# A change to a kernel

A Trainium2 kernel in raw Bass. Each change is traced through the code before it is run; then its result is given, and at the end why.

## The inputs

From the reference program:

~~~python
kernel_name = 'mk_xattn_seq_d4_seqx_r8_5d1ffe'
~~~

The reference program's inputs, by name, type and shape:

~~~text
x: float32 [64, 64, 256]
ctx_2048: float32 [64, 64, 256]
mask_BxS2_bf1: bool [64, 64]
L0_xattn_Wn: float32 [64, 64]
L0_xattn_bn: float32 [64]
L0_xattn_Wm: float32 [64, 64]
L0_xattn_bm: float32 [64]
L0_xattn_Wl: float32 [64, 64]
L0_xattn_bl: float32 [64]
L0_xattn_Wo: float32 [64, 64]
L0_xattn_bo: float32 [64]
L1_xattn_Wq: float32 [256, 256]
L1_xattn_Wk: float32 [256, 256]
L1_xattn_Wv: float32 [256, 256]
L1_xattn_Wo: float32 [256, 256]
L1_xattn_ln_gamma: float32 [256]
L1_xattn_ln_beta: float32 [256]
L1_xattn_gate: float32 [1]
L2_xattn_Wq: float32 [256, 256]
L2_xattn_Wk: float32 [256, 256]
L2_xattn_Wv: float32 [256, 256]
L2_xattn_Wo: float32 [256, 256]
L2_xattn_ln_gamma: float32 [256]
L2_xattn_ln_beta: float32 [256]
L2_xattn_gate: float32 [1]
L3_xattn_w_q: float32 [256, 256]
L3_xattn_w_k: float32 [256, 256]
L3_xattn_w_v: float32 [256, 256]
L3_xattn_w_o: float32 [256, 256]
L3_xattn_alpha: float32 []
~~~

## The kernel

This version passes the check below. Parts that the changes do not touch are left out, as marked.

~~~python
from contextlib import ExitStack
import concourse.bass as bass
from concourse import mybir
F32 = mybir.dt.float32
F32R = mybir.dt.float32r
U8 = mybir.dt.uint8
ALU = mybir.AluOpType
ACT = mybir.ActivationFunctionType
AX_X = mybir.AxisListType.X
P = 128
B, C, D = 64, 64, 256
NH, HD = 16, 16
GB = 8
NG = B // GB
NP = GB // 2
TOK = GB * C
HALF = TOK // 2
NK = D // P
NJ = NH // 2
EPS = 1e-5
VW = HD + 1
V0W = C + 1
NS = 3 + 2 * NK + 3
def group_order(front):
    def p(name, i):
        return [("P", name, i)]
    def at(kind, l, *i):
        return [(kind, l, n) for n in i]
    def S(l, i):
        return at("S", l, i) if l or front else []
    def X(l, i):
        return at("X", l, i) if l or front else []
    def T(l, i):
        return at("T", l, i) if l or front else []
# ... lines 35 to 38 left out
    def f(name, i):
        return nxt(("P", name, i))
    def H(n):
        return [("H", n)]
    def L(n):
        return [("L", n)]
    def copied(name, i):
        return [("E", name, i)]
# ... lines 47 to 58 stand in the diff
    o += T(0, 3) + S(0, 6) + S(0, 7) + A(0, 0) + A(0, 1) + A(0, 2) + X(0, 4) + X(0, 5) + A(0, 3) + X(0, 6) + S(3, 0)
    o += p("O2", 1) + X(0, 7) + T(0, 4) + T(0, 5) + T(0, 6) + T(0, 7) + X(3, 0) + p("XN", 0) + f("K1", 0) + S(3, 1) + T(3, 0)
    o += A(0, 4) + A(0, 5) + A(0, 6) + X(3, 1) + A(0, 7) + p("PV", 0) + T(3, 1) + p("XN", 1) + f("K1", 1)
# ... lines 62 to 66 left out
    def p(*names):
        return [("P", n, 0) for n in names]
    def f(name, i):
        return [("P", name, i)]
# ... lines 71 to 81 left out
def build(nc, x, ctx_in, mask, w, cst, out):
    ORDER = group_order(True)
    LAST_ORDER = group_order(False)
    PROLOGUE = prologue_order()
# ... lines 86 to 99 left out
    BANK_LAST, NTH_LAST, _ = fills_of(LAST_ORDER)
    BANK_PRO, NTH_PRO, PRO_FILLS = fills_of(PROLOGUE)
    def slots_of(order):
        units = [s for s in order if s[0] == "T" and (s[1] == 0 and s[2] % 2 == 0 or s[1] in (1, 2))]
        return {(l, i // 2 if l == 0 else i): n % 2 for n, (_, l, i) in enumerate(units)}
# ... lines 105 to 110 stand in the diff
        f = step + (c,)
        if g is None:
            return BANK_PRO[f], NTH_PRO[f]
# ... lines 114 to 117 left out
    with ExitStack() as stack:
        def sb(name, shape, dt=F32):
            return stack.enter_context(nc.sbuf_tensor(name, shape, dt))
        def pair_of(name, shape):
            return sb(name + "_hi", shape, F32R), sb(name + "_lo", shape, F32R)
        def sem(name):
            return stack.enter_context(nc.semaphore(name))
        def bank(name):
            return stack.enter_context(nc.psum_tensor(name, [P, 512], F32))
        const = sb("const", [P, 2 * P + 6])
# ... lines 128 to 142 stand in the diff
        o_bias = sb("o_bias", [P, 2, NK])
        gate_in = sb("gate_in", [3, 1])
        scale_row = sb("scale_row", [NS, P])
        scale_col = sb("scale_col", [P, NS])
        w0_cols = scale_col[:, 3 + 2 * NK:NS]
        gates, gamma = scale_col[:, 0:3], scale_col[:, 3:3 + 2 * NK].rearrange("p (l k) -> p l k", l=2)
        tgates = sb("tgates", [P, 2])
# ... lines 150 to 156 stand in the diff
        x_raw = sb("x_raw", [P, NP, D])
        c_raw = sb("c_raw", [P, NP, D])
        mrow_u8 = sb("mrow_u8", [P, NP, P], U8)
        stats = sb("stats", [P, 2 * NP, 6])
# ... lines 161 to 169 left out
        xT = sb("xT", [P, NK, TOK])
        cT = pair_of("cT", [P, NK, TOK])
        nT = pair_of("nT", [P, NK, TOK])
        mn = pair_of("mn", [P, NP, D])
# ... lines 174 to 183 stand in the diff
        kv_product = scratch[:, 2:10].rearrange("p a b -> p (a b)").rearrange("p (n m h) -> p n m h", n=4, m=NK)
# ... lines 185 to 201 stand in the diff
        probs3T = scratch[:, 10:12]
# ... lines 203 to 209 stand in the diff
        def half_of(t, h):
            return t[:].rearrange("f k (p q c) -> f q k p c", p=NP, q=2)[:, h]
        def batch_of(i):
# ... lines 213 to 215 left out
        full, freed = [sem(f"full{i}") for i in range(8)], [sem(f"freed{i}") for i in range(8)]
        bo_loaded, w0_bias_loaded = sem("bo_loaded"), sem("w0_bias_loaded")
        w0_loaded, w3_loaded, w1_loaded, w2_loaded = sem("w0_loaded"), sem("w3_loaded"), sem("w1_loaded"), sem("w2_loaded")
        const_loaded, mask_loaded, beta_loaded = sem("const_loaded"), sem("mask_loaded"), sem("beta_loaded")
        gates_loaded, gates_spread, gamma_loaded = sem("gates_loaded"), sem("gates_spread"), sem("gamma_loaded")
        group_loaded = sem("group_loaded")
        cleared, w0_ready = sem("cleared"), sem("w0_ready")
        mask_ready, mix_col_ready, mask_sum_ready = sem("mask_ready"), sem("mix_col_ready"), sem("mask_sum_ready")
# ... lines 224 to 237 stand in the diff
        attn_hi, sums_ready, stored = sem("attn_hi"), sem("sums_ready"), sem("stored")
        result_free = sem("result_free")
        x_g = x.rearrange("(g p h) c d -> g (h c) p d", p=NP, h=2)
        c_g = ctx_in.rearrange("(g p h) c d -> g (h c) p d", p=NP, h=2)
# ... lines 242 to 247 left out
        def _(sp):
            def hold(signal, n):
                sp.wait_ge(signal, n)
                sp.sem_inc(sp_held, 1)
            def load_group(g):
                sp.dma_start(x_raw[:], x_g[g]).then_inc(group_loaded, 16)
                sp.dma_start(c_raw[:], c_g[g]).then_inc(group_loaded, 16)
                sp.dma_start(mrow_u8[:].rearrange("r p k -> r (p k)"),
                             m_g[g].unsqueeze(0).broadcast_to([P, TOK])).then_inc(group_loaded, 16)
            def prefetch(g):
                for f in FRONT[:12]:
                    bk, n = fill(g, f, False)
# ... lines 260 to 263 left out
            def store(g, last):
                for q in range(2):
                    bk, n = fill(g, ("P", "PV", q), last)
                    hold(freed[bk], released(bk, n))
                    sp.dma_start(y_g[g, q], result[:, 2 * q:2 * q + 2, :]).then_inc(stored, 16)
                sp.wait_ge(stored, 32 * g + 32)
                sp.sem_inc(result_free, 1)
            sp.dma_start(const[:], cst).then_inc(const_loaded, 16)
            for i, n in enumerate(("Wn", "Wm", "Wo", "Wl")):
                sp.dma_start(w0_raw[:, i, :], w[f"L0_xattn_{n}"].unsqueeze(0).broadcast_to([2, C, C])).then_inc(w0_loaded, 16)
# ... lines 274 to 292 left out
        def _(pe):
# ... lines 294 to 315 left out
            def wait_banks(g, last, filling, consumed=(), front=()):
                at = None if g is None else 0
                need = {}
                for f, before in ([(filling, 1)] if filling else []) + [(f, 0) for f in consumed]:
                    bk, n = fill(at, f[:3], last, *f[3:])
                    need[bk] = max(need.get(bk, 0), released(bk, n - before))
                for f in front:
                    bk, n = fill(at, f, False)
# ... lines 324 to 326 left out
            def start_fill(g, step, last, c=0, consumed=(), front=()):
                wait_banks(g, last, step + (c,), consumed, front)
                bk, _ = fill(g, step, last, c)
                return psum[bk], full[bk]
            def fronts(*names):
                return [("P", name, i) for name in names for i in range(2)]
            def front_halves(g, name, banks, signals):
# ... lines 334 to 339 left out
                for n in range(NK * NP):
                    k, p = n // NP, n % NP
                    for h in range(2):
                        rows = slice(C * h, C * h + C)
                        to = banks[h][:, C * n:C * n + C]
# ... lines 345 to 350 left out
            def proj_step(g, step, last):
# ... lines 352 to 361 left out
                o, signal = start_fill(g, step, last, consumed=used, front=fronts("nT") if name in ("V1", "K2", "V2") and i == 0 else ())
                if name in ("xT", "cT", "nT", "Mn", "Mm"):
                    o2, signal2 = start_fill(g, ("P", name, 1), last)
# ... lines 365 to 371 left out
                if name in ("Mn", "Mm"):
                    src, wi = (x_norm, 0) if name == "Mn" else (c_norm, 1)
# ... lines 374 to 379 left out
                    for n in range(2):
                        for c in range(2):
                            for to, done, rows in ((o, signal, slice(0, C)), (o2, signal2, slice(C, 2 * C))):
                                mm_ = pe.matmul(to[C * c:C * c + C, D * n:D * n + D], w0T[rows, wi, rows], src[rows, 2 * n + c, :],
                                                start=True, stop=True)
                                if n == 1 and c == 1:
                                    mm_.then_inc(done, 1)
# ... lines 387 to 395 left out
                elif name in ("V1", "V2", "V3"):
                    l = int(name[1])
                    for q in range(2):
                        mm_ = tokens_by_features(o[:, D * q:D * q + D], nT if l < 3 else cT, f"v{l}", 2 * i + q)
                elif name in ("Q1", "Q2"):
                    l = int(name[1])
                    pe.wait_ge(state_split, 4 * g + (2 * l - 1 + i))
# ... lines 403 to 412 stand in the diff
                    for q in range(2):
                        p = 2 * i + q
                        for k in range(NK):
                            mm_ = pe.transpose(o[:, D * q + P * k:D * q + P * k + P], state[:, k, P * p:P * p + P], ident)
# ... lines 417 to 420 left out
                mm_.then_inc(signal, 1)
            def weight_step(step):
                name = step[1]
                used = {"W0": ["W0T"], "MS": ["MT"], "VW3": ["Wo3T"]}.get(name, [])
                o, signal = start_fill(None, step, False, consumed=[("P", n, 0) for n in used])
                if name == "MT":
                    pe.wait_ge(const_loaded, 16)
# ... lines 428 to 459 left out
                elif name in ("VB1", "VB2"):
                    l = int(name[2])
                    pe.wait_ge(bias_step, 2 * l)
                    for m in range(NK):
                        mm_ = pe.transpose(o[:, P * m:P * m + P], v_bias_wide[:, l - 1, m, :], ident)
                else:
# ... lines 466 to 495 stand in the diff
                            for to, done, rows in halves:
                                mm_ = pe.matmul(to[:, D * u:D * u + D], mn[a][rows, i // 2, P * u:P * u + P], mm[b][rows, i // 2, :],
                                                start=part == 0, stop=part == 2)
                                if u == 1 and part == 2:
                                    mm_.then_inc(done, 1)
                    return
# ... lines 502 to 515 stand in the diff
                        p = 2 * i + q
                        for k in range(NK):
                            mm_ = pe.matmul(o[:, P * q:P * q + P], state[:, k, P * p:P * p + P], k3T[:, k, P * p:P * p + P],
                                            start=k == 0, stop=k == NK - 1)
                mm_.then_inc(signal, 1)
            def turn_halves(banks, signals, blocks):
                pe.sem_inc(pe_held, 1)
                for n, src in enumerate(blocks):
                    for h in range(2):
                        rows = slice(C * h, C * h + C)
                        mm_ = pe.transpose(banks[h][:, C * n:C * n + C], src[rows], ident[rows, rows])
                        if n == len(blocks) - 1:
                            mm_.then_inc(signals[h], 1)
            def turn_step(g, step, last):
                _, l, i = step
                if l == 0:
                    if i % 2:
                        return
# ... lines 534 to 548 stand in the diff
                    for q in range(2):
                        mm_ = pe.transpose(o[:, P * q:P * q + P], probs3[:, 2 * i + q].rearrange("t b s -> t (b s)"), ident)
                    mm_.then_inc(signal, 1)
            def weighted_step(g, step, last):
# ... lines 553 to 558 left out
                at = 2 * slot(g, l, i if l else i // 2, last)
                first = step if l or i % 2 == 0 else ("A", 0, i - 1)
                if first == step:
                    o, signal = start_fill(g, step, last, consumed=used, front=front)
                else:
                    wait_banks(g, last, None, consumed=used)
                    bk, _ = fill(g, first, last)
                    o, signal = psum[bk], full[bk]
                if l == 0:
                    for u in range(2):
                        cols = slice((2 * (i % 2) + u) * V0W, (2 * (i % 2) + u + 1) * V0W)
                        for s in range(2):
                            for q in range(2):
                                t0 = D * (i % 2) + P * s + C * u
                                mm_ = pe.matmul(o[C * q:C * q + C, cols], probsT[:, at + q, t0:t0 + C], v0[:, batch_of(i), s, :],
                                                start=s == 0, stop=s == 1)
                    if i % 2:
# ... lines 576 to 584 stand in the diff
                    if step[0] == "P":
                        proj_step(g, step, last)
                    elif step[0] == "S":
# ... lines 588 to 592 left out
            for bk in range(8):
                pe.sem_inc(freed[bk], PER[bk])
# ... lines 595 to 609 left out
        def _(act):
            def filled(g, step, last, c=0):
                bk, n = fill(g, step, last, c)
                act.wait_ge(full[bk], n)
                return psum[bk], freed[bk]
            def proj_step(g, step, last):
                _, name, i = step
                if name == "xT":
                    o, free = filled(g, step, last)
                    act.activation(half_of(xT, i), by_pairs(o), ACT.Copy).then_inc(free, 1)
                elif name in ("cT", "nT"):
                    o, _ = filled(g, step, last)
                    act.activation(half_of((cT if name == "cT" else nT)[0], i), by_pairs(o), ACT.Copy).then_inc(ctx_hi, 1)
                elif name in ("Mn", "Mm"):
# ... lines 624 to 627 left out
                    dst, col = (mn, 0) if name == "Mn" else (mm, 1)
                    act.activation(dst[0][:, 2 * i:2 * i + 2, :], o[:].rearrange("c (q t) -> c q t", q=2), ACT.Identity,
                                   bias=w0_cols[:, col:col + 1]).then_inc(m_hi, 1)
                elif name in ("K1", "K2"):
                    o, free = filled(g, step, last)
# ... lines 633 to 639 stand in the diff
                        act.wait_ge(free, released(bk, n))
# ... lines 641 to 650 stand in the diff
                    act.activation(k3T[:, i, :], o[:], ACT.Copy).then_inc(free, 1)
                elif name == "V3":
                    o, free = filled(g, step, last)
# ... lines 654 to 667 stand in the diff
            def state_high(g, n, last):
                if n < 2:
                    act.wait_ge(state_ready, 2 * g + (n + 1))
                else:
                    bk, nth = fill(g, ("P", "O1", n - 2), last)
                    act.wait_ge(freed[bk], released(bk, nth))
# ... lines 674 to 695 stand in the diff
                        rows = slice(C * h, C * h + C)
                        ins = act.activation(probs3[rows, 2 * i:2 * i + 2, h, :],
                                             shifted[rows, i, 0:P].rearrange("t (q k) -> t q k", q=2), ACT.Exp)
                    ins.then_inc(exps, 1)
            def turn_step(g, step, last):
                _, l, i = step
                for c in range(2 if l in (1, 2) else 1):
                    o, free = filled(g, step, last, c)
                    at = 2 * slot(g, l, i // 2 if l == 0 else i, last) + (i % 2 if l == 0 else c) if l < 3 else None
# ... lines 705 to 711 stand in the diff
                        act.activation(probs3T[:, i, :], o[:, 0:D], ACT.Copy).then_inc(free, 1)
            def weight_step(step):
# ... lines 714 to 718 left out
                if name in ("VB1", "VB2"):
                    act.activation(v_bias_row[int(name[2]) - 1], o[:, 0:D], ACT.Copy).then_inc(free, 1)
                elif name == "Wo3T":
                    act.activation(wo3T, v, ACT.Identity, scale=gates[:, 2:3]).then_inc(free, 1)
                elif name == "M3":
                    act.activation(wT["k3"][0][:], v, ACT.Copy, scale=D ** -0.5).then_inc(w_hi, 1)
                elif name == "VW3":
                    act.activation(wT["v3"][0][:], v, ACT.Copy).then_inc(w_hi, 1)
                else:
                    which, l = name[1], int(name[2])
                    if which == "o":
                        act.activation(wT[which + name[2]][0][:], v, ACT.Identity, scale=tgates[:, l - 1:l]).then_inc(w_hi, 1)
                    elif which == "q":
                        act.activation(wT[which + name[2]][0][:], v, ACT.Copy).then_inc(w_hi, 1)
                    else:
                        for k in range(NK):
                            ins = act.activation(wT[which + name[2]][0][:, k, :], v[:, k, :], ACT.Identity,
                                                 scale=gamma[:, l - 1, k:k + 1])
                        ins.then_inc(w_hi, 1)
# ... lines 738 to 749 left out
            def normalise_rows(part):
# ... lines 751 to 753 left out
                src, dst = ((x_raw, x_norm), (c_raw, c_norm))[part]
# ... lines 755 to 760 left out
            def bias_columns(l):
                for n, bias in ((2 * l - 2, k_bias), (2 * l - 1, v_bias)):
                    act.wait_ge(kv_ready, n + 1)
                    for m in range(NK):
# ... lines 765 to 773 stand in the diff
            act.dma_start(mask_u8[:], mask.rearrange("(p h) s -> p (h s)", h=2)).then_inc(mask_loaded, 16)
            for i, n in enumerate(("bn", "bm", "bl")):
                act.dma_start(scale_row[3 + 2 * NK + i:4 + 2 * NK + i, :].rearrange("r (h c) -> r h c", h=2),
                              w[f"L0_xattn_{n}"].unsqueeze(0).unsqueeze(0).broadcast_to([1, 2, C])).then_inc(w0_bias_loaded, 16)
# ... lines 778 to 804 left out
        def _(dve):
            def filled(g, step, last):
                bk, n = fill(g, step, last)
                dve.wait_ge(full[bk], n)
# ... lines 809 to 814 left out
            def proj_step(g, step, last):
# ... lines 816 to 824 left out
                elif name in ("cT", "nT"):
# ... lines 826 to 828 left out
                    dve.wait_ge(ctx_hi, n if g is None else 4 * g + (4 + n))
                    dve.tensor_tensor(half_of(lo, i), by_pairs(o), half_of(hi, i).bitcast(F32), ALU.subtract).then_inc(free, 1)
                elif name in ("Mn", "Mm"):
# ... lines 832 to 834 left out
                    dve.wait_ge(m_hi, n if g is None else 4 * g + (4 + n))
                    each = slice(2 * i, 2 * i + 2)
                    dve.scalar_tensor_tensor(out=lo[:, each, :], in0=o[:].rearrange("c (q t) -> c q t", q=2),
                                             scalar=w0_cols[:, col:col + 1], in1=hi[:, each, :].bitcast(F32), op0=ALU.add,
                                             op1=ALU.subtract).then_inc(free, 1)
# ... lines 840 to 848 stand in the diff
                    l = int(name[1])
                    for k in range(NK):
                        half = slice(HALF * i, HALF * i + HALF)
                        ins = dve.scalar_tensor_tensor(out=state[:, k, half], in0=o[:, HALF * k:HALF * k + HALF],
# ... lines 853 to 855 left out
                elif name == "PV":
# ... lines 857 to 859 left out
                    dve.wait_ge(recip_ready, 10 * g + (9 + i))
# ... lines 861 to 865 left out
            def scores_step(g, step, last):
# ... lines 867 to 871 left out
                elif l < 3:
                    sv = s[:].rearrange("t (j k) -> t j k", k=C)
                    dve.tensor_reduce(negmax[:, i % 2, :], sv, AX_X, ALU.max, negate=True).then_inc(rowmax, 1)
                    if l == 2 or i >= 2:
                        dve.wait_ge(exps, 18 * g + (8 * (l - 1) + i - 1))
                    dve.wait_ge(rowmax, 18 * g + (8 * l - 8 + i + 1))
                    dve.tensor_tensor(shifted[:, i % 2, :].rearrange("t (j k) -> t j k", k=C), sv,
                                      negmax[:, i % 2, :].unsqueeze(2).broadcast_to([P, NJ, C]),
                                      ALU.add).then_inc(free, 1)
                else:
                    sv = s[:, 0:2 * P].rearrange("t (q h k) -> t q h k", q=2, h=2)
                    for h in range(2):
                        rows = slice(C * h, C * h + C)
                        ins = dve.tensor_reduce(negmax[rows, i, 0:2], sv[rows, :, h, :], AX_X, ALU.max, negate=True)
                    ins.then_inc(rowmax, 1)
                    dve.wait_ge(exps, 18 * g + (15 + i))
                    dve.wait_ge(rowmax, 18 * g + (17 + i))
                    for h in range(2):
                        rows = slice(C * h, C * h + C)
# ... lines 891 to 893 left out
            def sums_step(g, i):
                dve.wait_ge(exps, 18 * g + (17 + i))
                dve.reduce_sum(sums3[:, i, :], probs3[:, 2 * i:2 * i + 2].rearrange("t q h k -> t q (h k)"), AX_X).then_inc(sums_ready, 1)
                dve.wait_ge(sums_ready, 2 * g + (i + 1))
                dve.reciprocal(recip3[:, i, :], sums3[:, i, :]).then_inc(recip_ready, 1)
            def weighted_step(g, step, last):
                _, l, i = step
                if l == 0:
# ... lines 902 to 905 left out
                    sums = o[:, 0:4 * V0W].rearrange("t (h u v) -> t h u v", h=2, u=2)
                    rz = recip0[:, p % 2, :].rearrange("t (h u) -> t h u", h=2)
                    dve.reciprocal(rz, sums[:, :, :, C]).then_inc(recip0_ready, 1)
                    dve.wait_ge(recip0_ready, ahead(g, 4) + (p + 1))
                    x_scaled = sums[:, :, :, 0:C]
                    dve.tensor_tensor(x_scaled, x_scaled, rz.unsqueeze(3).broadcast_to([P, 2, 2, C]), ALU.mult).then_inc(scaled, 1)
                    dve.wait_ge(scaled, ahead(g, 4) + (p + 1))
                    into, residual = [t[:].rearrange("f u (n r h c) -> f n h r u c", n=2, r=2, h=2)[:, p % 2, p // 2] for t in (state_in, xT)]
                    dve.tensor_tensor(into, x_scaled, residual, ALU.add).then_inc(free, 1)
                    if p == NP - 1:
                        dve.wait_ge(free, n)
                        dve.sem_inc(state_ready, 2)
                    return
# ... lines 919 to 930 stand in the diff
                for t, src in ((p, x_raw), (NP + p, c_raw)):
                    ins = dve.bn_stats(stats[:, t, :], src[:, p, :])
                ins.then_inc(stats_ready, 1)
            def moments_step(g):
                dve.wait_ge(stats_ready, NP if g is None else NP * g + 2 * NP)
# ... lines 936 to 939 left out
            def weight_step(step):
                name = step[1]
                if name in ("Wo3T", "VB1", "VB2"):
                    return
                o, free, n = filled(None, step, False)
                if name == "MT":
# ... lines 946 to 952 stand in the diff
                    dve.tensor_copy(w0T[:], o[:, 0:3 * P].rearrange("a (i b) -> a i b", i=3)).then_inc(free, 1)
                elif name == "W0":
                    dve.wait_ge(bo_loaded, 16)
# ... lines 956 to 958 left out
                elif name == "MS":
                    dve.tensor_scalar(mask_sum[:], o[:, 0:B // 2], 0.5, None, ALU.max).then_inc(free, 1)
                    dve.wait_ge(free, n)
                    dve.reciprocal(mix_col[:], mask_sum[:]).then_inc(mask_sum_ready, 1)
                    dve.wait_ge(mask_sum_ready, 1)
                    dve.tensor_tensor(mix_col[:], mix_col[:], mask_col[:], ALU.mult).then_inc(mix_col_ready, 1)
                    dve.wait_ge(mix_col_ready, 1)
                else:
# ... lines 967 to 969 left out
                    dve.wait_ge(w_hi, SPLIT_WEIGHTS.index(step) + 1)
# ... lines 971 to 1044 left out
        def _(pool):
# ... lines 1046 to 1053 left out
            def front(g):
# ... lines 1055 to 1058 left out
                if g is None:
                    bk, n = fill(None, ("P", "MT", 0), False)
                    hold(freed[bk], released(bk, n))
                for h in range(2):
                    rows = slice(C * h, C * h + C)
                    pool.tensor_scalar(drop_row[rows], mrow_u8[rows, :, C * h:C * h + C], -1.0, 1.0, ALU.mult, ALU.add).then_inc(mix_step, 1)
# ... lines 1065 to 1067 left out
                pool.tensor_tensor(mix[:], ident_half[:].unsqueeze(1).broadcast_to(each),
                                   mask_col[:, pairs].unsqueeze(2).broadcast_to(each), ALU.mult).then_inc(mix_step, 1)
# ... lines 1070 to 1072 left out
                pool.tensor_tensor(drop_row, drop_row, mix_col[:, pairs].unsqueeze(2).broadcast_to(each),
                                   ALU.mult).then_inc(mix_step, 1)
                pool.wait_ge(mix_step, 4 * nth)
                pool.tensor_tensor(mix[:], drop_row, mix[:], ALU.add).then_inc(mix_ready, 1)
            def normalise(g):
# ... lines 1078 to 1080 left out
                for t in list(range(NP, 2 * NP)) + list(range(NP)):
                    src, dst = (x_raw, x_norm) if t < NP else (c_raw, c_norm)
# ... lines 1083 to 1085 left out
            for n, name in enumerate(("L1_xattn_gate", "L2_xattn_gate", "L3_xattn_alpha")):
                pool.dma_start(gate_in[n:n + 1, :], w[name].unsqueeze(0)).then_inc(gates_loaded, 16)
            for l in (1, 2):
                for k in range(NK):
                    pool.dma_start(scale_row[3 + NK * (l - 1) + k:4 + NK * (l - 1) + k, :],
                                   w[f"L{l}_xattn_ln_gamma"][P * k:P * k + P].unsqueeze(0)).then_inc(gamma_loaded, 16)
            for l in (1, 2):
                pool.dma_start(beta_row[:, l - 1, :], w[f"L{l}_xattn_ln_beta"].unsqueeze(0).broadcast_to([P, D])).then_inc(beta_loaded, 16)
            pool.memset(half_neg[:], -0.5).then_inc(half_ready, 1)
            pool.wait_ge(half_ready, 1)
            front(None)
            deviations(1)
# ... lines 1098 to 1107 stand in the diff
            for l in (1, 2):
                bk, n = fill(None, ("P", f"VB{l}", 0), False)
                pool.wait_ge(freed[bk], released(bk, n))
                pool.tensor_tensor(kv_product[:, 2 * l - 1], raw[f"o{l}"][:], v_bias_row[l - 1].unsqueeze(1).broadcast_to([P, NK, D]),
                                   ALU.mult).then_inc(o_product_ready, 1)
# ... lines 1113 to 1120 left out
def kernel(**inputs):
# ... lines 1122 to 1135 left out
    rows = _np.arange(P)
    same_batch = rows[:, None] // C == rows[None, :] // C
    head_parity = (rows[:, None] // HD % 2 == _np.arange(2)[None, :]) * HD ** -0.5
    own_slot = rows[:, None] // (2 * HD) == _np.arange(4)[None, :]
    const = dram("const", _np.concatenate([_np.eye(P), same_batch, head_parity, own_slot], axis=1).astype(_np.float32))
# ... lines 1141 to 1144 left out
~~~

## The check

Each version is built for the chip and then run in the instruction-level simulator with its race detector on. The run must end, and the outputs must be finite and agree with the reference within bounds. A version can fail by a data race, a semaphore race, a deadlock, NaN or inf, wrong values, a read of memory that it has not written, or a refusal by the build. The simulator fills memory that was never written with NaN and refuses most reads of bytes that still belong to an earlier tile.

## Change 1, to the kernel above

~~~diff
--- before.py
+++ after.py
@@ -47,12 +47,12 @@
     o = [("SC", 0)]
     o += H(0) + nxt(("ST", 0)) + L(0) + p("V3", 0) + p("K3", 0) + nxt(("ST", 1)) + p("Q1", 0) + H(1) + p("V1", 0)
     o += copied("K3", 0) + nxt(("ST", 2)) + L(1) + S(1, 0) + S(1, 1) + S(1, 2) + S(1, 3) + X(1, 0) + p("Q1", 1) + p("V1", 1)
-    o += X(1, 1) + X(1, 2) + S(1, 4) + S(1, 5) + copied("V1", 1) + X(1, 3) + T(1, 0) + S(1, 6) + S(1, 7) + X(1, 4) + T(1, 1)
+    o += X(1, 1) + X(1, 2) + copied("V1", 1) + X(1, 3) + T(1, 0) + S(1, 4) + S(1, 5) + S(1, 6) + S(1, 7) + X(1, 4) + T(1, 1)
     o += X(1, 5) + X(1, 6) + p("V3", 1) + X(1, 7) + A(1, 0) + nxt(("ST", 3)) + A(1, 1) + T(1, 2) + nxt(("MV", 0)) + T(1, 3)
     o += p("K2", 0) + p("AT1", 0) + copied("K2", 0) + A(1, 2) + A(1, 3) + p("O1", 0) + f("V0", 0) + H(2) + L(2) + p("AT1", 1)
-    o += p("K2", 1) + p("Q2", 0) + p("O1", 1) + H(3) + p("V2", 0) + L(3) + S(2, 0) + S(2, 1) + X(2, 0) + S(2, 2) + S(2, 3)
-    o += p("Q2", 1) + X(2, 1) + copied("Q2", 1) + X(2, 2) + p("K3", 1) + f("V0", 1) + X(2, 3) + T(2, 0) + S(2, 4) + S(2, 5)
-    o += T(2, 1) + f("xT", 0) + f("xT", 1) + X(2, 4) + S(2, 6) + S(2, 7) + X(2, 5) + p("V2", 1) + f("Mn", 0) + f("Mn", 1)
+    o += p("K2", 1) + p("Q2", 0) + p("O1", 1) + H(3) + p("V2", 0) + L(3) + S(2, 0) + S(2, 1) + S(2, 2) + S(2, 3) + X(2, 0)
+    o += p("Q2", 1) + X(2, 1) + copied("Q2", 1) + X(2, 2) + p("K3", 1) + f("V0", 1) + X(2, 3) + T(2, 0) + S(2, 4) + S(2, 5) + S(2, 6) + S(2, 7)
+    o += T(2, 1) + f("xT", 0) + f("xT", 1) + X(2, 4) + X(2, 5) + p("V2", 1) + f("Mn", 0) + f("Mn", 1)
     o += f("Mm", 0) + f("Mm", 1) + X(2, 6) + A(2, 0) + A(2, 1) + X(2, 7) + f("cT", 0) + f("cT", 1) + T(2, 2) + f("nT", 0)
     o += f("nT", 1) + T(2, 3) + S(0, 0) + S(0, 1) + p("AT2", 0) + A(2, 2) + X(0, 0) + X(0, 1) + A(2, 3) + S(0, 2) + S(0, 3)
     o += T(0, 0) + T(0, 1) + p("O2", 0) + X(0, 2) + p("AT2", 1) + X(0, 3) + copied("AT2", 1) + S(0, 4) + S(0, 5) + T(0, 2)
@@ -105,6 +105,11 @@
     SLOT, SLOT_LAST, SLOT_PRO = slots_of(ORDER), slots_of(LAST_ORDER), slots_of(PROLOGUE)
     def slot(g, l, u, last):
         return (SLOT_PRO if g is None else SLOT_LAST if last else SLOT)[l, u]
+    def rows_of(order):
+        return {s[1:]: n % 8 for n, s in enumerate(s for s in order if s[0] == "X" and s[1] < 3)}
+    ROW, ROW_LAST, ROW_PRO = rows_of(ORDER), rows_of(LAST_ORDER), rows_of(PROLOGUE)
+    def exp_row(g, l, i, last):
+        return (ROW_PRO if g is None else ROW_LAST if last else ROW)[l, i]
     def ahead(g, per):
         return 0 if g is None else per * g + per
     def fill(g, step, last, c=0):
@@ -128,15 +133,17 @@
         ident = const[:, 0:P]
         block = const[:, P:2 * P]
         parity = const[:, 2 * P:2 * P + 2]
-        own_slot = const[:, 2 * P + 2:2 * P + 6]
         w0T = sb("w0T", [P, 3, P])
         wv0 = sb("wv0", [P, P])
         v0_bias = sb("v0_bias", [P, 2, C])
-        work = sb("work", [P, 12, NK * D])
+        work = sb("work", [P, 14, NK * D])
         kbd = [sb(f"kbd{l}", [P, NK, GB, 2, C]) for l in (1, 2)]
-        raw_home = [t[:].rearrange("p k b q s -> p (k b q s)").rearrange("p (i n) -> p i n", i=4) for t in kbd] + [work[:, 8:12, :]]
+        raw_home = [t[:].rearrange("p k b q s -> p (k b q s)").rearrange("p (i n) -> p i n", i=4) for t in kbd]
+        state = sb("state", [P, NK, TOK])
         raw = {f"{n}{l + 1}": raw_home[l][:, i, :].rearrange("o (k h) -> o k h", k=NK)
-               for l in range(3) for i, n in enumerate("qkvo")}
+               for l in range(2) for i, n in enumerate("qkvo")}
+        raw |= {f"{n}3": (work[:, 12 + i, :] if i < 2 else state[:, i - 2, :]).rearrange("o (k h) -> o k h", k=NK)
+                for i, n in enumerate("qkvo")}
         wT = {n: pair_of(f"wT_{n}", [P, NK, D]) for n in ("q1", "k1", "v1", "o1", "q2", "k2", "v2", "o2", "k3", "v3")}
         k_bias = sb("k_bias", [P, 2, NK])
         v_bias = sb("v_bias", [P, 2, NK])
@@ -150,7 +157,8 @@
         mask_u8 = sb("mask_u8", [B // 2, P], U8)
         mask_f = sb("mask_f", [B // 2, P])
         mask_col = sb("mask_col", [P, B // 2])
-        group_mask = sb("group_mask", [P, NP])
+        group_mask = sb("group_mask", [P, GB])
+        mask_keys = sb("mask_keys", [P, B // 2, 2])
         mask_sum = sb("mask_sum", [P, B // 2])
         mix_col = sb("mix_col", [P, B // 2])
         half_neg = sb("half_neg", [P, 2 * NP])
@@ -174,10 +182,7 @@
         mm = pair_of("mm", [P, NP, D])
         v0 = sb("v0", [P, GB, 2, V0W])
         state_in = sb("state_in", [P, NK, TOK])
-        state = sb("state", [P, NK, TOK])
-        o_sorted = [state[:, l, :].rearrange("o (m h) -> o m h", m=NK) for l in range(2)]
         state_hl = pair_of("state", [P, NK, HALF])
-        own_row = sb("own_row", [P, 2])
         own_bias = sb("own_bias", [P, 2, 2, NK])
         scratch = sb("scratch", [P, 13, D])
         w0_bd = scratch[:, 0:2].rearrange("p a b -> p (a b)").rearrange("p (i b) -> p i b", i=4)
@@ -185,17 +190,17 @@
         v_bias_row = [kv_product[:, 2 * l, 0, :] for l in range(2)]
         w0_raw = scratch[:, 10].rearrange("p (i c) -> p i c", i=4)
         beta_row = scratch[:, 11:13]
-        v2 = [sb(f"v2_{l}", [P, NP, NH, 2, VW]) for l in (1, 2)]
-        qe = work[:, 8:12, :].rearrange("p a b -> p (a b)").rearrange("p (k b q t) -> p k b q t", k=NK, b=GB, q=2)
+        v2 = [sb(f"v2_{l}", [P, GB, NJ, 2, VW]) for l in (1, 2)]
+        queries = work[:, 12:14, :]
         negmax = sb("negmax", [P, 2, NJ])
         negmax0 = sb("negmax0", [P, GB, 2])
         shifted = sb("shifted", [P, 2, 512])
         wo3T = shifted[:, :, 0:D]
-        probs = work[:, 0:4, :]
-        probsT = work[:, 4:8, :]
+        probs = work[:, 0:8, :]
+        probsT = work[:, 8:12, :]
         recip = sb("recip", [P, 2, NH])
         recip0 = sb("recip0", [P, 2, 4])
-        attn = sb("attn", [P, NP, 2, NJ, HD])
+        attn = sb("attn", [P, NP, NH, HD])
         attnT = pair_of("attnT", [P, 2, HALF])
         k3T = scratch[:, 6:10].rearrange("p (k a) b -> p k (a b)", k=NK)
         v3 = scratch[:, 2:6]
@@ -203,7 +208,7 @@
         sums3 = sb("sums3", [P, 2, 2])
         recip3 = sb("recip3", [P, 2, 2])
         probs3 = sb("probs3", [P, NP, 2, C])
-        result = attn[:].rearrange("t p h j d -> t (p h j d)").rearrange("t (p h) -> t p h", p=NP)
+        result = attn[:].rearrange("t p n d -> t p (n d)")
         v_bias_wide = result[:, 2:4, :].rearrange("p l (m c) -> p l m c", m=NK)
         bl_wide, bo_row = result[:, 0, 0:P], result[:, 1, 0:C]
         psum = [bank(f"psum{i}") for i in range(8)]
@@ -224,14 +229,14 @@
         tanh_ready, bl_ready = sem("tanh_ready"), sem("bl_ready")
         pool_held, sp_held, dve_held, act_held, pe_held = sem("pool_held"), sem("sp_held"), sem("dve_held"), sem("act_held"), sem("pe_held")
         mask_set = sem("mask_set")
-        w_hi, o_sorted_ready = sem("w_hi"), sem("o_sorted_ready")
+        w_hi, mask_turned = sem("w_hi"), sem("mask_turned")
         stats_ready, mv_ready = sem("stats_ready"), sem("mv_ready")
         ve_ready, rstd_ready, normed = sem("ve_ready"), sem("rstd_ready"), sem("normed")
         mix_step, mix_ready = sem("mix_step"), sem("mix_ready")
         half_ready = sem("half_ready")
         norm_bias_ready, x_normed = sem("norm_bias_ready"), sem("x_normed")
         m_hi, ctx_hi, kv_ready = sem("m_hi"), sem("ctx_hi"), sem("kv_ready")
-        own_ready, own_bias_ready, ident_ready, keys_ready = sem("own_ready"), sem("own_bias_ready"), sem("ident_ready"), sem("keys_ready")
+        own_bias_ready, ident_ready, keys_ready = sem("own_bias_ready"), sem("ident_ready"), sem("keys_ready")
         bias_step, o_product_ready = sem("bias_step"), sem("o_product_ready")
         rowmax0, recip0_ready, state_ready = sem("rowmax0"), sem("recip0_ready"), sem("state_ready")
         rowmax, exps, recip_ready, scaled, state_hi, state_split = sem("rowmax"), sem("exps"), sem("recip_ready"), sem("scaled"), sem("state_hi"), sem("state_split")
@@ -403,10 +408,9 @@
                     mm_ = half_group(o, f"q{l}", state_hl)
                 elif name in ("AT1", "AT2"):
                     for q in range(2):
-                        p = 2 * i + q
-                        for h in range(2):
-                            mm_ = pe.transpose(o[:, (2 * q + h) * P:(2 * q + h + 1) * P],
-                                               attn[:, p, h].rearrange("t j d -> t (j d)"), ident)
+                        for k in range(NK):
+                            mm_ = pe.transpose(o[:, (2 * q + k) * P:(2 * q + k + 1) * P],
+                                               attn[:, 2 * i + q, NJ * k:NJ * k + NJ, :].rearrange("t n d -> t (n d)"), ident)
                 elif name in ("O1", "O2"):
                     mm_ = half_group(o, f"o{name[1]}", attnT)
                 elif name == "XN":
@@ -466,30 +470,27 @@
                     which, l = name[1], name[2]
                     if which == "q":
                         pe.wait_ge(w1_loaded if l == "1" else w2_loaded, 64)
-                    src = raw[which + l] if which != "o" else o_sorted[int(l) - 1]
-                    if which == "o":
-                        pe.wait_ge(o_sorted_ready, int(l))
+                    src = raw[which + l]
                     for k in range(NK):
                         for m in range(NK):
                             mm_ = pe.transpose(o[:, D * k + P * m:D * k + P * m + P], src[:, m, P * k:P * k + P], ident)
                 mm_.then_inc(signal, 1)
             def scores_step(g, step, last):
                 _, l, i = step
-                if l < 3 and i % 2:
+                if l == 0 and i % 2 or l in (1, 2) and i % 4:
                     return
                 used, front = [], ()
                 if l == 0 and i == 0:
                     used = fronts("Mn", "Mm")
-                elif l < 3 and l and i % 4 == 0:
+                elif l < 3 and l:
                     used = [("P", f"Q{l}", i // 4)]
                     if l == 2 and i == 0:
                         used += [("P", "K2", 0), ("P", "K2", 1)]
                 elif l == 3:
                     used = [("P", "O2", i), ("P", "K3", 0), ("P", "K3", 1)]
                 o, signal = start_fill(g, step, last, consumed=used, front=front)
-                if l < 3:
+                if l == 0:
                     o2, signal2 = start_fill(g, ("S", l, i + 1), last)
-                if l == 0:
                     halves = ((o, signal, slice(0, C)), (o2, signal2, slice(C, 2 * C)))
                     for u in range(2):
                         for part, (a, b) in enumerate(((0, 0), (0, 1), (1, 0))):
@@ -502,14 +503,17 @@
                 elif l < 3:
                     if l == 1 and i == 0:
                         pe.wait_ge(keys_ready, g + 1)
-                    for c in range(NK):
-                        for h in range(2):
-                            for to, done, rows in ((o, signal, slice(0, C)), (o2, signal2, slice(C, 2 * C))):
-                                dst = to[:, D * c:D * c + D].rearrange("t (r h s) -> t r h s", r=2, h=2)[:, :, h, :]
-                                mm_ = pe.matmul(dst, qe[rows, c, i + h].rearrange("p q t -> p (q t)"),
-                                                kbd[l - 1][rows, c, i + h], start=True, stop=True)
-                                if c == NK - 1 and h == 1:
-                                    mm_.then_inc(done, 1)
+                    strips = [(o, signal)] + [start_fill(g, ("S", l, i + r), last) for r in range(1, 4)]
+                    for n in range(2 * NK):
+                        p, k = n // NK, n % NK
+                        for r, (to, done) in enumerate(strips):
+                            rows = slice(32 * r, 32 * r + 32)
+                            for c in range(2):
+                                b = i + 2 * p + c
+                                mm_ = pe.matmul(to[C * c:C * c + C, P * n:P * n + P], queries[rows, k, C * b:C * b + C],
+                                                kbd[l - 1][rows, k, b].rearrange("p q s -> p (q s)"), start=True, stop=True)
+                            if n == 2 * NK - 1:
+                                mm_.then_inc(done, 1)
                     return
                 else:
                     for q in range(2):
@@ -534,15 +538,15 @@
                     o, signal = start_fill(g, step, last, consumed=[("S", 0, i)])
                     o2, signal2 = start_fill(g, ("T", 0, i + 1), last, consumed=[("S", 0, i + 1)])
                     turn_halves((o, o2), (signal, signal2),
-                                [probs[:, 2 * slot(g, 0, i // 2, last) + n % 2, D * u + P * s:D * u + P * s + P]
+                                [probs[:, exp_row(g, 0, n, last), D * u + P * s:D * u + P * s + P]
                                  for n in (i, i + 1) for s in range(2) for u in range(2)])
                 elif l < 3:
                     o, signal = start_fill(g, step, last)
                     o2, signal2 = start_fill(g, step, last, 1)
-                    pe.wait_ge(exps, 18 * g + (8 * (l - 1) + 2 * i + 2))
-                    at = 2 * slot(g, l, i, last)
-                    e = probs[:, at:at + 2, :].rearrange("t a (j k) -> t (a j) k", k=P)
-                    turn_halves((o, o2), (signal, signal2), [e[:, j, :] for j in range(NJ)])
+                    pe.wait_ge(exps, 18 * g + (8 * (l - 1) + 4 * (i // 2) + 4))
+                    turn_halves((o, o2), (signal, signal2),
+                                [probs[:, exp_row(g, l, 4 * (i // 2) + r, last), D * (i % 2) + P * k:D * (i % 2) + P * k + P]
+                                 for k in range(NK) for r in range(4)])
                 else:
                     o, signal = start_fill(g, step, last)
                     pe.wait_ge(exps, 18 * g + (17 + i))
@@ -576,9 +580,9 @@
                         mm_.then_inc(signal, 1)
                     return
                 for j in range(NJ):
-                    for q in range(2):
-                        mm_ = pe.matmul(o[C * q:C * q + C, 2 * VW * j:2 * VW * (j + 1)], probsT[:, at + q, C * j:C * j + C],
-                                        v2[l - 1][:, i, 2 * j + q].rearrange("k b v -> k (b v)"), start=True, stop=True)
+                    for c in range(2):
+                        mm_ = pe.matmul(o[C * c:C * c + C, 2 * VW * j:2 * VW * (j + 1)], probsT[:, at + c, C * j:C * j + C],
+                                        v2[l - 1][:, 2 * i + c, j].rearrange("k q v -> k (q v)"), start=True, stop=True)
                 mm_.then_inc(signal, 1)
             def iteration(g, last):
                 for step in (LAST_ORDER if last else ORDER):
@@ -633,7 +637,7 @@
                     l = int(name[1])
                     for h in range(2):
                         ins = act.activation(kbd[l - 1][:, i, :, h, :], o[:].rearrange("p (b s) -> p b s", s=C), ACT.Identity,
-                                             scale=own_row[:, h:h + 1], bias=own_bias[:, l - 1, h, i:i + 1])
+                                             scale=parity[:, h:h + 1], bias=own_bias[:, l - 1, h, i:i + 1])
                     ins.then_inc(free, 1)
                     if l == 1 and i:
                         bk, n = fill(g, step, last)
@@ -641,10 +645,11 @@
                         act.sem_inc(keys_ready, 1)
                 elif name in ("V1", "V2"):
                     o, free = filled(g, step, last)
-                    for h in range(2):
-                        rows = slice(C * h, C * h + C)
-                        ins = act.activation(v2[int(name[1]) - 1][rows, 2 * i:2 * i + 2, :, h, 0:HD],
-                                             o[rows, :].rearrange("k (q n v) -> k q n v", q=2, n=NH), ACT.Copy)
+                    values = v2[int(name[1]) - 1][:, 4 * i:4 * i + 4].rearrange("k (p c) j q v -> k c q p j v", c=2)
+                    for c in range(2):
+                        for q in range(2):
+                            ins = act.activation(values[C * q:C * q + C, c, q, :, :, 0:HD],
+                                                 o[C * c:C * c + C, :].rearrange("k (p j q v) -> k q p j v", p=2, q=2, v=HD)[:, q], ACT.Copy)
                     ins.then_inc(free, 1)
                 elif name == "K3":
                     o, free = filled(g, step, last)
@@ -654,14 +659,12 @@
                     act.activation(v3[:, 2 * i:2 * i + 2, :], o[:].rearrange("s (q h) -> s q h", q=2), ACT.Copy).then_inc(free, 1)
                 elif name in ("Q1", "Q2"):
                     o, free = filled(g, step, last)
-                    for q in range(2):
-                        ins = act.activation(qe[:, :, 4 * i:4 * i + 4, q, :], o[:].rearrange("p (k b t) -> p k b t", k=NK, t=C),
-                                             ACT.Identity, scale=parity[:, q:q + 1])
-                    ins.then_inc(free, 1)
+                    act.activation(queries[:, :, HALF * i:HALF * i + HALF], o[:].rearrange("p (k t) -> p k t", k=NK),
+                                   ACT.Copy).then_inc(free, 1)
                 elif name in ("AT1", "AT2"):
                     o, _ = filled(g, step, last)
-                    act.activation(attnT[0][:].rearrange("f q (b t) -> f q b t", t=C),
-                                   o[:].rearrange("f (b q t) -> f q b t", q=2, t=C), ACT.Copy).then_inc(attn_hi, 1)
+                    act.activation(attnT[0][:].rearrange("f k (p t) -> f p k t", p=2),
+                                   o[:].rearrange("f (p k t) -> f p k t", p=2, k=NK), ACT.Copy).then_inc(attn_hi, 1)
                 elif name == "XN":
                     o, free = filled(g, step, last)
                     act.activation(result[:, 2 * i:2 * i + 2, :], o[:].rearrange("s (q h) -> s q h", q=2), ACT.Copy).then_inc(free, 1)
@@ -674,22 +677,21 @@
                 half = slice(HALF * (n % 2), HALF * (n % 2) + HALF)
                 act.activation(state_hl[0][:], (state_in if n < 2 else state)[:, :, half], ACT.Copy).then_inc(state_hi, 1)
             def set_mask(g):
+                act.wait_ge(mask_turned, 1)
                 act.sem_inc(act_held, 1)
-                act.activation(group_mask[:], mask_col[:, bass.ds(NP * g, NP)], ACT.Copy).then_inc(mask_set, 1)
+                act.activation(group_mask[:].rearrange("k (p c) -> k p c", c=2), mask_keys[:, bass.ds(NP * g, NP), :], ACT.Copy).then_inc(mask_set, 1)
             def exp_step(g, step, last):
                 _, l, i = step
                 bk, n = fill(g, ("S", l, i), last)
                 if l == 0:
                     act.wait_ge(rowmax0, ahead(g, 8) + (i + 1))
                     for u in range(2):
-                        ins = act.activation(probs[:, 2 * slot(g, 0, i // 2, last) + i % 2, D * u:D * u + D], psum[bk][:, D * u:D * u + D], ACT.Exp,
+                        ins = act.activation(probs[:, exp_row(g, 0, i, last), D * u:D * u + D], psum[bk][:, D * u:D * u + D], ACT.Exp,
                                              bias=negmax0[:, i, u:u + 1])
                     ins.then_inc(freed[bk], 1)
                 elif l < 3:
                     act.wait_ge(freed[bk], released(bk, n))
-                    at = 2 * slot(g, l, i // 2, last)
-                    e = probs[:, at:at + 2, D * (i % 2):D * (i % 2) + D]
-                    act.activation(e, shifted[:, i % 2, :].rearrange("t (c k) -> t c k", c=NK), ACT.Exp).then_inc(exps, 1)
+                    act.activation(probs[:, exp_row(g, l, i, last), :], shifted[:, i % 2, :], ACT.Exp).then_inc(exps, 1)
                 else:
                     act.wait_ge(freed[bk], released(bk, n))
                     for h in range(2):
@@ -705,7 +707,7 @@
                     if l in (1, 2):
                         if l == 1 and i == 0 and c == 0:
                             act.wait_ge(mask_set, g + 1)
-                        act.activation(probsT[:, at, :], o[:], ACT.Copy, scale=group_mask[:, i:i + 1]).then_inc(free, 1)
+                        act.activation(probsT[:, at, :], o[:], ACT.Copy, scale=group_mask[:, 2 * i + c:2 * i + c + 1]).then_inc(free, 1)
                     elif l == 0:
                         act.activation(probsT[:, at, :], o[:], ACT.Copy).then_inc(free, 1)
                     else:
@@ -765,9 +767,9 @@
                         ins = row_sum(kv_product[:, n, m, :], bias[:, l - 1, m:m + 1])
                 ins.then_inc(bias_step, 1)
                 act.wait_ge(bias_step, 2 * l - 1)
-                act.wait_ge(own_ready, 1)
+                act.wait_ge(const_loaded, 16)
                 for h in range(2):
-                    ins = act.activation(own_bias[:, l - 1, h, :], k_bias[:, l - 1, :], ACT.Copy, scale=own_row[:, h:h + 1])
+                    ins = act.activation(own_bias[:, l - 1, h, :], k_bias[:, l - 1, :], ACT.Copy, scale=parity[:, h:h + 1])
                 ins.then_inc(own_bias_ready, 1)
                 act.wait_ge(own_bias_ready, l)
                 act.activation(v_bias_wide[:, l - 1], v_bias[:, l - 1, :].unsqueeze(2).broadcast_to([P, NK, P]), ACT.Copy).then_inc(bias_step, 1)
@@ -840,9 +842,9 @@
                 elif name in ("AT1", "AT2"):
                     o, free, _ = filled(g, step, last)
                     dve.wait_ge(attn_hi, 4 * g + (2 * int(name[2]) - 1 + i))
-                    dve.tensor_tensor(attnT[1][:].rearrange("f q (b t) -> f q b t", t=C),
-                                      o[:].rearrange("f (b q t) -> f q b t", q=2, t=C),
-                                      attnT[0][:].bitcast(F32).rearrange("f q (b t) -> f q b t", t=C),
+                    dve.tensor_tensor(attnT[1][:].rearrange("f k (p t) -> f p k t", p=2),
+                                      o[:].rearrange("f (p k t) -> f p k t", p=2, k=NK),
+                                      attnT[0][:].bitcast(F32).rearrange("f k (p t) -> f p k t", p=2),
                                       ALU.subtract).then_inc(free, 1)
                 elif name in ("O1", "O2"):
                     o, free, _ = filled(g, step, last)
@@ -919,12 +921,11 @@
                 if l == 1 and i == 0:
                     dve.wait_ge(result_free, g + 1)
                 o, free, _ = filled(g, step, last)
-                sums = o[:, 0:NJ * 2 * VW].rearrange("t (j h v) -> t j h v", j=NJ, h=2)
-                rz = recip[:, i % 2, :].rearrange("t (j h) -> t j h", j=NJ)
-                dve.reciprocal(rz, sums[:, :, :, VW - 1]).then_inc(recip_ready, 1)
+                sums = o[:, 0:NH * VW].rearrange("t (n v) -> t n v", n=NH)
+                dve.reciprocal(recip[:, i % 2, :], sums[:, :, VW - 1]).then_inc(recip_ready, 1)
                 dve.wait_ge(recip_ready, 10 * g + (4 * (l - 1) + i + 1))
-                dve.tensor_tensor(attn[:, i].rearrange("t h j d -> t j h d"), sums[:, :, :, 0:HD],
-                                  rz.unsqueeze(3).broadcast_to([P, NJ, 2, HD]), ALU.mult).then_inc(free, 1)
+                dve.tensor_tensor(attn[:, i], sums[:, :, 0:HD], recip[:, i % 2, :].unsqueeze(2).broadcast_to([P, NH, HD]),
+                                  ALU.mult).then_inc(free, 1)
             def stats_step(g, p):
                 if p == 0:
                     dve.wait_ge(group_loaded, 48 if g is None else 48 * g + 96)
@@ -946,7 +947,11 @@
                     dve.tensor_copy(mask_col[:], o[:, 0:B // 2]).then_inc(free, 1)
                     dve.wait_ge(const_loaded, 16)
                     dve.tensor_tensor(ident_half[:], ident[:, 0:C], ident[:, C:P], ALU.add).then_inc(ident_ready, 1)
-                    dve.tensor_tensor(own_row[:], own_slot[:, 0:2], own_slot[:, 2:4], ALU.add).then_inc(own_ready, 1)
+                    dve.wait_ge(free, n)
+                    for c in range(2):
+                        for q in range(2):
+                            ins = dve.tensor_copy(mask_keys[C * q:C * q + C, :, c], mask_col[C * c:C * c + C, :])
+                    ins.then_inc(mask_turned, 1)
                 elif name == "GT":
                     dve.tensor_copy(scale_col[:], o[:, 0:NS]).then_inc(free, 1)
                 elif name == "W0T":
@@ -1098,10 +1103,6 @@
             pool.wait_ge(beta_loaded, 32)
             for l, loaded in ((1, w1_loaded), (2, w2_loaded)):
                 hold(loaded, 64)
-                for m in range(NK):
-                    ins = pool.tensor_copy(o_sorted[l - 1][:, m, :].rearrange("o (q j d) -> o q j d", q=2, d=HD),
-                                           raw[f"o{l}"][:, m, :].rearrange("o (j q d) -> o q j d", q=2, d=HD))
-                ins.then_inc(o_sorted_ready, 1)
                 for n, name in enumerate("kv"):
                     pool.tensor_tensor(kv_product[:, 2 * l - 2 + n], raw[f"{name}{l}"][:],
                                        beta_row[:, l - 1, :].unsqueeze(1).broadcast_to([P, NK, D]), ALU.mult).then_inc(kv_ready, 1)
~~~

### Trace

1. Hunks in order.
- ORDER: `S(1,4..7)`, `S(2,0..3)` and `S(2,4..7)` become contiguous; `copied("V1", 1)` moves.
- `exp_row`: row of `probs` by X index mod 8.
- SBUF: `work` 12 to 14 rows; `raw` 3 moves to `work[12:14]` and `state`; `state` is allocated earlier; `own_slot`, `own_row`, `o_sorted` go; `mask_keys` is new; `group_mask` has 8 columns; `v2`, `attn`, `result` get new shapes; `queries` replaces `qe`; `probs` 0:8, `probsT` 8:12.
- Semaphores: `mask_turned` in, `o_sorted_ready` and `own_ready` out.
- PE: AT transposes, raw "o", four-strip scores, T blocks, A operands.
- ACT: K, V, Q, AT, mask, exp, T scale, own bias.
- DVE: AT split, weighted, MT copies.
- Pool: sorting removed.

2. Strip shapes. For `S(1,0)`, n = 0..3 gives (p,k) = (0,0),(0,1),(1,0),(1,1). Strip r uses `rows = 32r..32r+32`, batch `b = i + 2p + c`, output partitions 64c..64c+63, columns 128n..128n+127. With i=0, b covers 0..3; with i=4, b covers 4..7, cols 256..511 of `queries`, the half written by Q at i=1. `used = [("P", f"Q{l}", i // 4)]` names that half. Row starts 0, 32, 64, 96 and column starts 0, 64 are legal tile positions. The last n ends at column 512, one bank.

3. Do two row tiles share a bank? The Trainium skill, in its PSUM page, says row tiles writing one bank collide. Here each r has its own `to` from `start_fill(g, ("S", l, i + r), last)`, and only row tile r writes it; the two c share a bank at different partitions, which that page allows. Every matmul has `start=True` and is alone on its columns, so cleared bits lose no sum. The increment sits on n=3 for c=0 and c=1, raising `done` once? The `if` is outside the c loop, so it attaches to `mm_` of c=1 alone: one increment, matching one fill. Matmuls complete in program order, so it covers strip r.

4. Values. Rows 32r..32r+31 of chunk k are heads 8k+2r and 8k+2r+1. `kbd` is `o*parity[:,h] + own_bias`, with `own_bias = k_bias*parity`; parity holds 0.25 on the head's own 16 rows. The factor 1/4 is applied once, since Q is now a plain Copy. That is (q·k)/4 per head, as before.

5. T(l,i): rows `4*(i//2)+r`, columns `D*(i%2)+P*k`, block index n = 4k+r. For T(1,3): strips 4..7, p=1, batches 6 and 7, that is 2i+c. Each [64,128] source becomes [128,64] with partition 64q+s. A uses `probsT[:, at+c, 64j..]` against `v2[:, 2i+c, j]`, j=4k+r, columns (q,v). Head 2j+q = 8k+2r+q, agreeing with step 4, and `sums` reads `(n v)` in that order. 8*34 = 272 columns fit.

6. `v2` data: V output partition 64c+s, pair 2i+p, is batch 4i+2p+c; destination `values[C*q.., c, q, ...]` is batch 4i+2p+c, partitions 64q+s. Both shapes are [64,2,8,16]. The zeros and ones column are set in lines left out; index structure (…, …, h, v) and size 64*34 are unchanged, so an indexed half fill still lands on the block-diagonal.

7. AT: columns (2q+k)*128 hold pair q, chunk k; both copies map (p k t) to k (p t). Features are in natural order, so the raw "o" weights fit, with no sorting. `o_sorted_ready` also implied loading; now only "q" waits `w1_loaded`/`w2_loaded`. The order of weight steps is left out; q before o is needed by k and v too.

8. Does K1 overwrite raw o1 in `kbd[0]` before PE reads it? The prologue order is left out. Pool also reads `raw["o1"]` for the bias product after VB1, so raw o1 already had to live late. Not decidable further.

9. Masks. `mask_keys[C*q.., :, c] = mask_col[C*c..]`: [64,32] both sides. `dve.wait_ge(free, n)` waits for the `mask_col` write, `filled` returning n as in MS. The last of four copies increments `mask_turned`; the engine is FIFO. ACT waits `mask_turned` before reading. `group_mask[:, 2i+c]` scales bank c, batch 2i+c, partition 64q+s. Correct.

10. `exp_row`: ORDER runs X1, X2, X0 with eight each, so row = i. X(2,0) overwrites row 0 that T(1,0), T(1,1) read; ACT has already waited on the full banks of T(1,1). X(2,4) follows T(1,3), X(0,0) follows T(2,3), the next X(1,0) follows T(0,7). PE's exps wait: T(1,0) needs 4, T(1,2) needs 8, T(2,2) needs 16; X(1,3), X(1,7), X(2,7) precede them in the order.

11. Can the grouped S deadlock? DVE S(1,6) waits exps for X(1,4); ACT before that has X(1,3), T(1,0). X(1,4) needs only S(1,4) freed. S(1,7) waits X(1,5), behind ACT T(1,1), whose PE part needs X(1,3). In layer 2, S(2,6) waits X(2,4), which sits behind T(2,1), xT 0 and xT 1. From S(2,6) on, PE fills S(2,7), T(2,1) twice, xT twice: fewer than eight, so if banks rotate in order none lands on S(2,6)'s bank. The bank assignment is left out. S(2,3) waits X(2,1), which ACT runs before `copied("Q2", 1)`, and the state split L(3) that Q2,1 needs precedes S(2,0).

12. Overwrites. Q2,0 writes `queries` after PE's S(1,7), via the full wait. `probsT` slots: T(1,2) follows A(1,0), T(1,3) follows A(1,1), T(2,2) follows A(2,0). Raw q3,k3 in `work[12:14]` are read before M3's full, which ACT passes before Q1. Raw v3,o3 in `state` are read before VW3 is full; DVE waits that before writing O1. Prologue `probs` and `probsT` lie in rows 0..11, clear of both.

13. Space in bytes per partition. const, w0T, wv0, v0_bias 3608; work 28672; kbd 16384; state 4096; wT 40960; small columns 612; x_raw, c_raw 8192; mrow, stats 704; masks 1344: 104572. xT and four pairs 36864; v0 4160; state_in, state_hl 8192; own_bias 32; scratch 13312; v2 17408; negmax 128; shifted 4096; recips 160; attn, attnT 8192; sums3, recip3, probs3 2080: 199196. Lines left out hold x_norm, c_norm (8192) and mix, ident_half and small statistics, roughly 2 KiB: about 209.5 thousand. Usable is about 208 KiB, about 212,800. It fits by some 3 KB, with the unseen part not exact.

14. Partition-shifted ACT and DVE copies move 64 partitions between starts 0 and 64; the Trainium skill does not say they are barred. PSUM reads are plain fp32. ACT's own bias waits `const_loaded` before reading `parity`.

15. Weighing: no printed line shows a fault. The riskiest access is the four row strips in PSUM, closed by one `start_fill` per r. Residual risks are SBUF space, the unseen prologue order around raw o1, and bank assignment. The forecast is that it passes.

Verdict before the run: it passes the check (chance of passing: 80 in 100).

### Result

The version passed the check. It also gave the right result on a Trainium2 chip.

## Why change 1 passed

A near version failed with a data race:

~~~text
RaceCondition: Single-core race (core 0)
READ(work) without proper synchronization with prior op WRITE(work) which is Activation instruction #54, but this READ is only synchronized with Activation instructions through #53.
Prior Instruction I-9057 : ACT Activation wait:S[full2]>=5 out=[dt.float32@work_set+5120:[[7168, 128], [1, 512]]] in=[dt.float32@psum2_set:[[512, 128], [1, 512]], 0, 1, 0] func=ActivationFunctionType.Copy  update:S[freed2]++1
[cut]
~~~

From that version to this one:

~~~diff
--- before.py
+++ after.py
@@ -139,7 +139,10 @@
         work = sb("work", [P, 14, NK * D])
         kbd = [sb(f"kbd{l}", [P, NK, GB, 2, C]) for l in (1, 2)]
-        raw_home = [t[:].rearrange("p k b q s -> p (k b q s)").rearrange("p (i n) -> p i n", i=4) for t in kbd] + [work[:, 10:14, :]]
+        raw_home = [t[:].rearrange("p k b q s -> p (k b q s)").rearrange("p (i n) -> p i n", i=4) for t in kbd]
+        state = sb("state", [P, NK, TOK])
         raw = {f"{n}{l + 1}": raw_home[l][:, i, :].rearrange("o (k h) -> o k h", k=NK)
-               for l in range(3) for i, n in enumerate("qkvo")}
+               for l in range(2) for i, n in enumerate("qkvo")}
+        raw |= {f"{n}3": (work[:, 12 + i, :] if i < 2 else state[:, i - 2, :]).rearrange("o (k h) -> o k h", k=NK)
+                for i, n in enumerate("qkvo")}
         wT = {n: pair_of(f"wT_{n}", [P, NK, D]) for n in ("q1", "k1", "v1", "o1", "q2", "k2", "v2", "o2", "k3", "v3")}
         k_bias = sb("k_bias", [P, 2, NK])
@@ -180,5 +183,4 @@
         v0 = sb("v0", [P, GB, 2, V0W])
         state_in = sb("state_in", [P, NK, TOK])
-        state = sb("state", [P, NK, TOK])
         state_hl = pair_of("state", [P, NK, HALF])
         own_bias = sb("own_bias", [P, 2, 2, NK])
~~~

The easiest place to break was the home of the layer-3 raw weights. The old kernel kept them in `work[:, 8:12, :]`, and `probs` and `probsT` ended at row 8. The change moves `probsT` to `work[:, 8:12, :]`.

The near version used `work[:, 10:14, :]`, so q3 and k3 lay on `probsT` rows 10 and 11. Its message names an ACT Copy writing 512 elements at `work_set+5120`. With 512 elements a row, that is row 10, `probsT[:, 2, :]`. The shape fits `act.activation(probsT[:, at, :], o[:], ACT.Copy)` with at = 2. The later read of `work` was ordered only through Activation #53, and the write is #54. The message does not name the reader; likely it is the PE's read of raw q3, whose waits did not reach that copy.

This version puts q3 and k3 at `work[:, 12 + i, :]` and v3 and o3 at `state[:, i - 2, :]`. Rows 12 and 13 are otherwise only `queries`, first written at Q1, and `state` is first written at O1, both after the prologue. The prologue's attention copies in rows 0 to 11 therefore share no bytes with any layer-3 raw weight.

The rule, from the message, is that a read must be synchronised with the prior write to the same bytes. The overlap comes from the code.

The trace in hindsight. Step 12 decided it: "Prologue `probs` and `probsT` lie in rows 0..11, clear of both." The near run shows what happens at row 10 without that.

Step 1 is false in "`result` get new shapes": `result` stays [128, 4, 256], and only its derivation from `attn` changes.

The byte sum of step 13 recounts to 199196 for the printed buffers; the rest was a guess. Steps 8 and 11 rested on left-out prologue order and bank assignment, and step 12 on unseen weight reads. The pass settles for this build that space suffices, that no deadlock occurs and that the simulator reports no race over raw o1. The right result on the chip was also reported.

To carry over. When a change enlarges or moves views of a shared buffer, compare the row range of every alias, including weights staged there during a prologue, against the views that prologue work already writes.
